# A change to a kernel

A Trainium2 kernel in Tile for eight cores. Each change is traced through the code before it is run; then its result is given, and at the end why.

## The inputs

From the reference program:

~~~python
kernel_name = 'mk_hybrid_d1_jaxref_r4_faa3c6'
~~~

The reference program's inputs, by name, type and shape, before any split over the cores:

~~~text
L0_attn_a_x: bfloat16 [4, 1024, 256]
L0_attn_a_Wq: bfloat16 [256, 256]
L0_attn_a_Wk: bfloat16 [256, 256]
L0_attn_a_Wv: bfloat16 [256, 256]
L0_attn_a_Wbeta: bfloat16 [256, 16]
L0_attn_a_Wg: bfloat16 [256, 256]
L0_attn_a_Wout: bfloat16 [256, 256]
L0_attn_a_ln_g: bfloat16 [256]
L0_attn_a_ln_b: bfloat16 [256]
L0_attn_b_w_q: bfloat16 [256, 256]
L0_attn_b_b_q: bfloat16 [256]
L0_attn_b_w_k: bfloat16 [256, 256]
L0_attn_b_b_k: bfloat16 [256]
L0_attn_b_w_v: bfloat16 [256, 256]
L0_attn_b_b_v: bfloat16 [256]
L0_attn_b_w_out: bfloat16 [256, 256]
L0_attn_b_b_out: bfloat16 [256]
L0_ffn_wf: bfloat16 [256, 256]
L0_ffn_uf: bfloat16 [256, 256]
L0_ffn_bf: bfloat16 [256]
L0_ffn_wi: bfloat16 [256, 256]
L0_ffn_ui: bfloat16 [256, 256]
L0_ffn_bi: bfloat16 [256]
L0_ffn_wc: bfloat16 [256, 256]
L0_ffn_uc: bfloat16 [256, 256]
L0_ffn_bc: bfloat16 [256]
L0_ffn_wo: bfloat16 [256, 256]
L0_ffn_uo: bfloat16 [256, 256]
L0_ffn_bo: bfloat16 [256]
L0_ffn_in_c: bfloat16 [256]
~~~

## The kernel

This version passes the check below. Parts that the changes do not touch are left out, as marked.

~~~python
import numpy as np
from contextlib import ExitStack
from concourse import mybir
import concourse.bass as bass
from concourse.replica_groups import get_cc_xor_peer_info
ALU = mybir.AluOpType
ACT = mybir.ActivationFunctionType
AX = mybir.AxisListType
F32 = mybir.dt.float32
F16 = mybir.dt.float16
BF = mybir.dt.bfloat16
PSUM = bass.MemoryType.PSUM
GROUPS = [list(range(8))]
NR = 9
T = 512
LN_EPS = 1e-5
def input_shard_spec():
    return {
        "L0_attn_a_Wq": (None, "hbm"),
        "L0_attn_a_Wk": (None, "hbm"),
        "L0_attn_a_Wv": (None, "hbm"),
        "L0_attn_a_Wbeta": (None, "hbm"),
    }
# ... lines 24 to 41 left out
    unp = np.zeros((128, 128), np.float32)
    unp[p, nat] = 1.0
# ... lines 44 to 46 left out
        rot = np.zeros((128, 128), np.float32)
        rot[src, p] = 1.0
# ... lines 49 to 56 left out
def kernel(tc, ins, outs):
    nc = tc.nc
    out = outs[0]
    I = {k.replace("L0_", ""): v for k, v in ins.items()}
# ... lines 61 to 64 left out
    with st:
        wp = st.enter_context(tc.tile_pool(name="wp", bufs=1))
        dp = st.enter_context(tc.tile_pool(name="dp", bufs=1, space=bass.MemoryType.DRAM))
        sp = st.enter_context(tc.tile_pool(name="sp", bufs=2))
        pid = nc.sync.partition_id()
        xa = wp.tile([128, 8, 256], BF, name="xa")
# ... lines 71 to 73 left out
        cm = wp.tile([128, len(names), 128], F16, name="cm")
        n0 = 9
        nc.scalar.dma_start(out=cm[:, 0:n0, :], in_=cdram[:, 0:n0, :])
        def C(n):
            return cm[:, names.index(n), :]
        wkqv = {}
        for n in ("Wk", "Wq", "Wv"):
            t = wp.tile([128, 2, 128], BF, name="t" + n)
            nc.scalar.dma_start(out=t[:], in_=I["attn_a_" + n].rearrange("(c p) m -> p c m", p=128))
            u = wp.tile([128, 2, 128], BF, name="u" + n)
            nc.gpsimd.tensor_copy(u[:].rearrange("p c (i h) -> p c i h", h=8), t[:].rearrange("p c (h i) -> p c i h", h=8))
            wkqv[n] = u
        wb_s = wp.tile([128, 2, 8], BF, name="wb_s")
        nc.scalar.dma_start(out=wb_s[:], in_=I["attn_a_Wbeta"].rearrange("(c p) m -> p c m", p=128))
        nc.scalar.dma_start(out=cm[:, n0:, :], in_=cdram[:, n0:, :])
        def load_nat(key, nm):
            t = wp.tile([128, 2, 256], BF, name=nm)
            nc.sync.dma_start(out=t[:], in_=I[key].rearrange("(c p) m -> p c m", p=128))
            return t
        def load_col(key, nm):
            t = wp.tile([128, 2], BF, name=nm)
            nc.sync.dma_start(out=t[:], in_=I[key].rearrange("(c p) -> p c", p=128))
            return t
        fw = {k: load_nat("ffn_" + k, k) for k in ("wi", "wf", "wc", "ui", "uf", "uc", "wo", "uo")}
        inc_ = load_col("ffn_in_c", "inc")
        brow = wp.tile([128, 4, 256], BF, name="brow")
# ... lines 100 to 102 left out
        ones16 = wp.tile([128, T], F16, name="ones16")
        nc.gpsimd.memset(ones16[:], 1.0)
        mhalf = wp.tile([128, 8], F32, name="mhalf")
        nc.gpsimd.memset(mhalf[:], -0.5)
        onesb = wp.tile([128, 1], BF, name="onesb")
        nc.gpsimd.memset(onesb[:], 1.0)
        identb = wp.tile([128, 128], BF, name="identb")
        nc.vector.tensor_copy(identb[:], C("ident"))
        wbr = wp.tile([128, 2, 16, 8], BF, name="wbr")
        nc.vector.tensor_copy(wbr[:], wb_s[:].unsqueeze(2).to_broadcast([128, 2, 16, 8]))
        mm = nc.tensor.matmul
        ACTE = {mybir.EngineType.Activation}
        def ln_stats(src_tiles, tag):
            n = len(src_tiles)
            mv = sp.tile([128, n, 2], F32, name="mv", tag="mv" + tag)
            for j, s in enumerate(src_tiles):
                stt = sp.tile([128, 6], F32, name="stt", tag="stt", bufs=4)
                nc.vector.bn_stats(out=stt[:], in_=s)
                nc.vector.bn_aggr(out=mv[:, j, :], in_=stt[:])
            ve = sp.tile([128, n], F32, name="ve", tag="ve" + tag)
            nc.vector.tensor_scalar(out=ve[:], in0=mv[:, :, 1], scalar1=LN_EPS, scalar2=None, op0=ALU.add)
            rs = sp.tile([128, n], F32, name="rs", tag="rs" + tag)
            nc.gpsimd.tensor_tensor(out=rs[:], in0=ve[:], in1=mhalf[:, 0:n], op=ALU.pow)
            nm = sp.tile([128, n], F32, name="nm", tag="nm" + tag)
            nc.vector.tensor_scalar(out=nm[:], in0=mv[:, :, 0], scalar1=-1.0, scalar2=None, op0=ALU.mult)
            return nm, rs
        def ln_centre(src_tiles, stats, act, unit):
# ... lines 130 to 133 left out
            for j in range(2):
                dg = sp.tile([128, 128], F16, name="dgl", tag="dgl", bufs=4)
# ... lines 136 to 141 left out
        def ln_transposed(xd, pss):
            for xc, dg, ps in zip(*xd, pss):
                for c in range(2):
                    if c == 0:
                        mm(ps[:, c, :], C("e00"), ones16[:, 0:128], start=True, stop=False)
                    mm(ps[:, c, :], xc[:, c * 128:(c + 1) * 128], dg[:], start=(c == 1), stop=True)
        def halves(ps):
            return [ps[:, :, j * 128:(j + 1) * 128] for j in range(2)]
        def a2a(dst, src, pattern, stream, kind="rearrange"):
            with tc.collective(replica_groups=GROUPS, shared_outs=[dst], sems=1, stream=stream) as cc:
                (r,) = cc.sems
                n = cc.remote_dma_broadcast_einops(dst, src, remote_sem=r, **{kind: pattern})
                cc.wait_inc(r, n, acquire=[dst])
        ph1 = ExitStack()
        pp = ph1.enter_context(tc.tile_pool(name="pp", bufs=1, space=PSUM, side="left", reuse_waits="tile"))
        phA = ExitStack()
        pA = phA.enter_context(tc.tile_pool(name="pA", bufs=1, space=PSUM, side="left", reuse_waits="tile"))
        phW = ExitStack()
        pW = phW.enter_context(tc.tile_pool(name="pW", bufs=1, space=PSUM, side="right", reuse_waits="tile"))
        phS = ExitStack()
        sa = phS.enter_context(tc.tile_pool(name="sa", bufs=2, reuse_waits="tile"))
        def bank_of(pool, tag, bufs=1):
            return lambda: pool.tile([128, T], F32, name="b_" + tag, tag=tag, bufs=bufs)[:]
        abank, smbank = bank_of(pA, "A", 2), bank_of(pA, "sm")
        obank, mbank = bank_of(pp, "o"), bank_of(pp, "misc")
        wbank = bank_of(pW, "w", 3)
        x2 = wp.tile([128, 4, 256], F32, name="x2")
        x1 = wp.tile([128, 4, 256], F32, name="x1")
        base = wp.tile([128, 4, 256], F32, name="base")
        kst = {}
        lastact = [None, None]
        lastdve = [None]
        lastth = [None]
        def ln_T(tiles, ps, act):
            n = len(tiles)
            mv = sp.tile([128, n, 2], F32, name="mvA", tag="mvA")
            xcs = []
            for j, t in enumerate(tiles):
                stt = sp.tile([128, 6], F32, name="stt", tag="stt", bufs=4)
                nc.vector.bn_stats(out=stt[:], in_=t)
                nc.vector.bn_aggr(out=mv[:, j, :], in_=stt[:])
                xc = sp.tile([128, 256], F16, name="xcA", tag="xcA", bufs=4)
                if act:
                    nm_ = sp.tile([128, 1], F32, name="nmA", tag="nmA", bufs=4)
                    nc.gpsimd.tensor_scalar(out=nm_[:], in0=mv[:, j, 0:1], scalar1=-1.0, scalar2=None, op0=ALU.mult)
                    nc.scalar.activation(xc[:], t, ACT.Identity, bias=nm_[:])
                else:
                    nc.vector.tensor_scalar(out=xc[:], in0=t, scalar1=mv[:, j, 0:1], scalar2=None, op0=ALU.subtract)
                xcs.append(xc)
            lv = sp.tile([128, n], F32, name="lv", tag="lvA")
            nc.scalar.activation(lv[:], mv[:, :, 1], ACT.Ln, bias=epsc[:])
            rs = sp.tile([128, n], F32, name="rsA", tag="rsA")
            lastact[1] = nc.scalar.activation(rs[:], lv[:], ACT.Exp, scale=-0.5)
            for j in range(n):
                dg = sp.tile([128, 128], F16, name="dgA", tag="dgA", bufs=4)
                if act or j % 2:
                    nc.scalar.mul(dg[:], C("ident"), rs[:, j:j + 1])
                else:
                    nc.vector.tensor_scalar(out=dg[:], in0=C("ident"), scalar1=rs[:, j:j + 1], scalar2=None, op0=ALU.mult)
                for c in range(2):
                    mm(ps(c)[:, j * 128:(j + 1) * 128], xcs[j][:, c * 128:(c + 1) * 128], dg[:], start=True, stop=True)
        def prep_x(tiles, act):
            G3 = [wbank() for _ in range(2)]
            ln_T(tiles, lambda c: G3[c], act)
            xt = sa.tile([128, 2, 512], F16, name="xt", tag="xt")
            (nc.scalar.copy if act else nc.vector.tensor_copy)(xt[:, 0, :], G3[0])
            nc.scalar.copy(xt[:, 1, :], G3[1])
            return xt
        def proj(xt, w, ps):
            for c in range(2):
                mm(ps, w(c), xt[:, c, :], start=(c == 0), stop=(c == 1))
            return ps
        def prep(hf, xt):
            def bank(tag, bufs):
                return wbank() if hf else {"A": abank, "sm": smbank, "o": obank, "misc": mbank}[tag]()
            kp = proj(xt, lambda c: wkqv["Wk"][:, c, :], bank("A", 2))
            def rnorm(ps, n2):
                sq = sa.tile([128, T], BF, name="sq", tag="sqn", bufs=1)
                nc.scalar.activation(sq[:], ps, ACT.Square)
                mm(n2, C("blk"), sq[:], start=True, stop=True)
                ln = sa.tile([128, T], F32, name="lnn", tag="lnn", bufs=1)
                nc.scalar.activation(ln[:], n2, ACT.Ln, scale=float(2.0 ** 20))
                rn = sa.tile([128, T], F32, name="rn", tag="rn", bufs=1)
                lastact[0] = nc.scalar.activation(rn[:], ln[:], ACT.Exp, scale=-0.5, bias=half20[:])
                return rn
            k = sa.tile([128, T], F16, name="k", tag="k")
            q = sa.tile([128, T], F16, name="q", tag="q")
            v = sa.tile([128, T], F16, name="v", tag="v")
            src = {"k": k, "v": v, "q": q}
            rot = {nm: sa.tile([128, NR - 1 - (nm == "v"), T], F16, name="rt" + nm, tag="rt" + nm) for nm in "kqv"}
            dsc = {nm: dp.tile([192, T], F16, name=f"d{nm}{hf}") for nm in "kqv"}
            def spill(nm):
                nc.sync.dma_start(out=dsc[nm][0:128, :], in_=src[nm][:])
                nc.sync.dma_start(out=dsc[nm][128:192, :], in_=src[nm][0:64, :])
            def direct(nm):
                nc.sync.dma_start(out=rot[nm][0:120, 0, :], in_=src[nm][8:128, :])
                nc.sync.dma_start(out=rot[nm][120:128, 0, :], in_=src[nm][0:8, :])
            def fetch(nm, r0, r1):
                base_ = dsc[nm][:, :]
                ap_ = bass.AP(base_.tensor, base_.offset + 8 * r0 * T, [(T, 128), (8 * T, r1 - r0 + 1), (1, T)])
                nc.sync.dma_start(out=rot[nm][:, r0 - 1:r1, :], in_=ap_)
            rk = rnorm(kp, bank("sm", 1))
            nc.vector.scalar_tensor_tensor(out=k[:], in0=rk[:], scalar=1e12, in1=kp, op0=ALU.min, op1=ALU.mult)
            direct("k")
            spill("k")
            bp = proj(xt, lambda c: wbr[:, c].rearrange("p h i -> p (h i)"), bank("misc", 1))
            e = sa.tile([128, T], F32, name="eb", tag="eb", bufs=1)
            nc.scalar.activation(e[:], bp, ACT.Exp, scale=-1.0)
            nc.vector.tensor_scalar(out=e[:], in0=e[:], scalar1=1e30, scalar2=None, op0=ALU.min)
            lb = sa.tile([128, T], F32, name="lb", tag="lb", bufs=1)
            nc.scalar.activation(lb[:], e[:], ACT.Ln, bias=one1[:])
            sb = sa.tile([128, T], F16, name="sb", tag="sb", bufs=1)
            nc.scalar.activation(sb[:], lb[:], ACT.Exp, scale=-0.5, bias=mln2[:])
            kap = sa.tile([128, T], F16, name="kap", tag="kap")
            nc.vector.tensor_tensor(out=kap[:], in0=k[:], in1=sb[:], op=ALU.mult)
            kap2 = sa.tile([128, T], F16, name="kap2", tag="kap2")
            nc.scalar.activation(kap2[:], kap[:], ACT.Square)
            beta = sa.tile([128, T], F32, name="beta", tag="beta", bufs=1)
            nc.scalar.activation(beta[:], lb[:], ACT.Exp, scale=-1.0)
            vp = proj(xt, lambda c: wkqv["Wv"][:, c, :], bank("o", 1))
            nc.vector.tensor_tensor(out=v[:], in0=beta[:], in1=vp, op=ALU.mult)
            direct("v")
            spill("v")
            qp = proj(xt, lambda c: wkqv["Wq"][:, c, :], bank("A", 2))
            rq = rnorm(qp, bank("sm", 1))
            lastdve[0] = nc.vector.scalar_tensor_tensor(out=q[:], in0=rq[:], scalar=1e12, in1=qp, op0=ALU.min, op1=ALU.mult)
            direct("q")
            spill("q")
            fetch("k", 2, 3)
# ... lines 271 to 278 left out
            kst[hf] = (k, q, v, kap, kap2, rot)
        epsc = wp.tile([128, 1], F32, name="epsc")
        nc.vector.memset(epsc[:], LN_EPS)
        one1 = wp.tile([128, 1], F32, name="one1")
        nc.vector.memset(one1[:], 1.0)
        half20 = wp.tile([128, 1], F32, name="half20")
        nc.vector.memset(half20[:], float(0.5 * 20 * np.log(2.0)))
        mln2 = wp.tile([128, 1], F32, name="mln2")
        nc.vector.memset(mln2[:], float(-0.5 * np.log(2.0)))
        slast = wp.tile([128, 16], F32, name="slast")
        oR = [wp.tile([128, 8, 64], BF, name=f"oR{h}") for h in range(2)]
        def scans(hf, mid=()):
            mid = dict(mid)
            k, q, v, kap, kap2, rot = kst[hf]
            Pool, DVE = nc.gpsimd, nc.vector
            kinds = [(r, kd) for r in range(NR) for kd in ((0,) if r in (0, 8) else (0, 1))]
            index = {e: i for i, e in enumerate(kinds)}
            ops = obank()
            As, sqs, Bs, Ps = {}, {}, {}, {}
            def sums(r):
                if 1 <= r < NR:
                    sm = smbank()
                    mm(sm, C(f"ir{r}"), kap[:], start=True, stop=True)
                    sqs[r] = sa.tile([128, T], F16, name="sqA", tag="sqA", bufs=2)
                    nc.scalar.activation(sqs[r][:], sm, ACT.Square)
            def decay(r):
                if r >= NR:
                    return
                A = As[r] = abank()
                mm(A, C("onesrow"), ones16[:], start=True, stop=False)
                if r == 0:
                    mm(A, C("neg2"), kap2[:], start=False, stop=True)
                else:
                    mm(A, C(f"ir{r}"), kap2[:], start=False, stop=False)
                    mm(A, C("neg"), sqs[r][:], start=False, stop=True)
            def rotated(src, r):
                ps = wbank()
                mm(ps, C(f"ir{r}"), src[:], start=True, stop=False)
                mm(ps, C("neg"), src[:], start=False, stop=True)
                return ps
            def opnds(r, kd):
                if r == 0:
                    return k[:], v[:], q[:]
                if kd == 0:
                    return rot["k"][:, r - 1, :], v[:], rot["q"][:, r - 1, :]
                return k[:], rot["v"][:, r - 1, :], q[:]
            def source(r):
                for kd in (0, 1):
                    if (r, kd) in index:
                        kj, vi, _ = opnds(r, kd)
                        early = hf == 0 and r == 2
                        if early:
                            kj, vi = (rotated(k, r), vi) if kd == 0 else (kj, rotated(v, r))
                        B = Bs[r, kd] = sa.tile([128, T], F16, name="B", tag="B", bufs=4)
                        (DVE if r == 0 or early else Pool).tensor_tensor(out=B[:], in0=vi, in1=kj, op=ALU.mult)
            def outputs(r):
                for kd in (0, 1):
                    if (r, kd) in Ps:
                        i = index[r, kd]
                        mm(ops, C("unp") if kd == 0 else C(f"pt{r}"), Ps[r, kd][:], start=(i == 0), stop=(i == 15),
                           skip_group_check=True)
            source(0)
            decay(0)
            sums(1)
            source(1)
            for r in range(NR):
                if r in mid:
                    mid[r]()
                sums(r + 2)
                decay(r + 1)
                here = [kd for kd in (0, 1) if (r, kd) in index]
                for kd in here:
                    i = index[r, kd]
                    S = sa.tile([128, T], BF, name="S", tag="S", bufs=4)
                    init = 0.0 if hf == 0 else slast[:, i:i + 1]
                    nc.vector.tensor_tensor_scan(out=S[:], data0=As[r], data1=Bs[r, kd][:], initial=init, op0=ALU.mult, op1=ALU.add)
                    if hf == 0:
                        nc.scalar.copy(slast[:, i:i + 1], S[:, T - 1:T])
                    P_ = Ps[r, kd] = sa.tile([128, T], BF, name="Pt", tag="Pt", bufs=4)
                    eng = Pool if (kd == 0 and r % 2 == 1 and (hf or r > 2)) else DVE
                    eng.tensor_tensor(out=P_[:], in0=S[:], in1=opnds(r, kd)[2], op=ALU.mult)
                source(r + 2)
                outputs(r - 1)
            outputs(NR - 1)
            oT = sa.tile([128, 8, 64], BF, name="oT", tag="oT")
            nc.scalar.copy(oT[:].rearrange("p r (j s) -> p j r s", j=2), ops.rearrange("p (j r s) -> p j r s", j=2, r=8))
            a2a(oR[hf][:], oT[:], "R p S f -> S p R f", f"o{hf}")
        fT = {}
        late = {}
        def weights():
            for n, scl in (("wi", .5), ("wf", .5), ("wc", 1.), ("ui", .25), ("uf", .25), ("uc", .5), ("wo", 1.), ("uo", .5)):
                ps = mbank().rearrange("p (a b) -> p a b", a=2)
                gi = ("wi", "wf", "wc", "wo").index(n) if n[0] == "w" else -1
                for ki in range(2):
                    for km in range(2):
                        o_ = ps[:, ki, km * 128:(km + 1) * 128]
                        mm(o_, fw[n][:, km, ki * 128:(ki + 1) * 128], identb[:], start=True, stop=(gi < 0))
                        if gi >= 0:
                            mm(o_, fw[n][:, km, 0:1].to_broadcast([128, 128]), C("neg"), start=False, stop=(ki == 1))
                            if ki == 0:
                                mm(o_, C("e00"), brow[:, gi, km * 128:(km + 1) * 128], start=False, stop=True)
                t = wp.tile([128, 2, 256], F16, name="wT" + n)
                nc.scalar.mul(t[:], ps, scl)
                fT[n] = t
            def without0(nm, raw, row):
                ps = mbank().rearrange("p (a b) -> p a b", a=2)
                for c in range(2):
                    mm(ps[:, c, :], C("neg"), raw[:, c, :], start=True, stop=False)
                    mm(ps[:, c, :], C("onesrow"), raw[:, 0, :], start=False, stop=True)
                t = wp.tile([128, 2, 256], F16, name=nm)
                nc.scalar.mul(t[:], ps, -1.0)
                row(t[0:1, 0, :])
                return t
            ps = mbank().rearrange("p (a b) -> p a b", a=2)
            for c in range(2):
                for e in range(2):
                    mm(ps[:, c, :], aw["q"][:, e, c * 128:(c + 1) * 128], aw["k"][:, e, :], start=(e == 0), stop=(e == 1))
            nb = wp.tile([128, 2], F32, name="nb")
            nc.scalar.mul(nb[:], ps[:, :, 0], -1.0 / 16)
            Mr = wp.tile([128, 2, 256], F16, name="Mr")
            for c in range(2):
                nc.scalar.activation(Mr[:, c, :], ps[:, c, :], ACT.Identity, scale=1.0 / 16, bias=nb[:, c:c + 1])
            def mrow(dst):
                ps = mbank()[0:1, 0:256]
                for e in range(2):
                    mm(ps, abq[:, e:e + 1], aw["k"][:, e, :], start=(e == 0), stop=(e == 1))
                nb2 = wp.tile([128, 1], F32, name="nb2")
                nc.scalar.mul(nb2[0:1, :], ps[:, 0:1], -1.0 / 16)
                nc.scalar.activation(dst, ps, ACT.Identity, scale=1.0 / 16, bias=nb2[0:1, :])
            late["M"] = without0("M", Mr, mrow)
            ps = mbank().rearrange("p (a b) -> p a b", a=2)
            for e in range(2):
                for f in range(2):
                    mm(ps[:, e, f * 128:(f + 1) * 128], aw["out"][:, f, e * 128:(e + 1) * 128], identb[:], start=True, stop=True)
            woT = wp.tile([128, 2, 256], BF, name="woT")
            nc.scalar.copy(woT[:], ps)
            ps = mbank().rearrange("p (a b) -> p a b", a=2)
            for c in range(2):
                for e in range(2):
                    mm(ps[:, c, :], aw["v"][:, e, c * 128:(c + 1) * 128], woT[:, e, :], start=(e == 0), stop=(e == 1))
            Vr = wp.tile([128, 2, 256], F16, name="Vr")
            nc.scalar.copy(Vr[:], ps)
            def vrow(dst):
                ps = mbank()[0:1, 0:256]
                mm(ps, identb[:, 0:1], bob[:], start=True, stop=False)
                for e in range(2):
                    mm(ps, abv[:, e:e + 1], woT[:, e, :], start=False, stop=(e == 1))
                nc.scalar.copy(dst, ps)
            late["Mvo"] = without0("Mvo", Vr, vrow)
        gate = {}
        c0T = wp.tile([128, 2, 64], F16, name="c0T")
        nc.gpsimd.tensor_scalar(out=c0T[:], in0=inc_[:].unsqueeze(2).to_broadcast([128, 2, 64]), scalar1=2.0, scalar2=None, op0=ALU.mult)
        g1 = wp.tile([128, 2, 512], F16, name="g1")
        gate["g1"] = g1
        lngf = wp.tile([128, 2], F32, name="lngf")
        lnbf = wp.tile([128, 2], F32, name="lnbf")
        xg = [wp.tile([128, 8, 4, 32], F16, name=f"xg{h}") for h in range(2)]
        def send_x(hf, xt):
            a2a(xg[hf][:], xt[:].rearrange("p c (j r s) -> p (c j) r s", j=2, r=8), "R p a S s -> S p R a s", f"g{hf}")
        def gates(hf):
            if hf == 0:
                nc.gpsimd.tensor_scalar(out=lngf[:], in0=lng[:], scalar1=0.5, scalar2=None, op0=ALU.mult)
                nc.gpsimd.tensor_scalar(out=lnbf[:], in0=lnb[:], scalar1=0.5, scalar2=None, op0=ALU.mult)
            xv = xg[hf][:].rearrange("p (b q) (c j) s -> p q c j b s", q=2, c=2)
            ps = wbank().rearrange("p (c n) -> p c n", c=2)
            for c in range(2):
                for e in range(2):
                    mm(ps[:, c, :], wg[:, e, c * 128:(c + 1) * 128], xv[:, 0, e], start=(e == 0), stop=(e == 1))
            th = sa.tile([128, 2, 256], F16, name="thg", tag="thg", bufs=1)
            nc.scalar.activation(th[:], ps, ACT.Tanh, scale=0.5)
            hh = sa.tile([128, 2, 256], F16, name="hh", tag="hh", bufs=1)
            nc.scalar.copy(hh[:], ps)
            sg = sa.tile([128, 2, 256], F16, name="sg", tag="sg", bufs=1)
            nc.gpsimd.tensor_tensor(out=sg[:], in0=th[:], in1=hh[:], op=ALU.mult)
            nc.gpsimd.tensor_tensor(out=sg[:], in0=sg[:], in1=hh[:], op=ALU.add)
            g2 = sa.tile([128, 2, 256], BF, name="g2", tag="g2", bufs=1)
            for c in range(2):
                nc.scalar.mul(g1[:, c, hf * 256:(hf + 1) * 256], sg[:, c, :], lngf[:, c:c + 1])
                nc.scalar.mul(g2[:, c, :], sg[:, c, :], lnbf[:, c:c + 1])
            ps = wbank().rearrange("p (a b) -> p a b", a=2)
            for j in range(2):
                jj = 2 * hf + j
                for c in range(2):
                    mm(ps[:, j, :], g2[:, c, j * 128:(j + 1) * 128], wout[:, c, :], start=(c == 0), stop=False)
                mm(ps[:, j, :], identb[:], xs[:, jj, :], start=False, stop=True)
            nc.scalar.copy(base[:, 2 * hf:2 * hf + 2, :], ps)
        order = ((0, "wi", "ui"), (1, "wf", "uf"), (2, "wc", "uc"))
        def ffn_first(pool, nm):
            g = pool(nm)
            for gi, w, u in order:
                for m in range(2):
                    for e in range(2):
                        mm(g[:, 2 * gi + m], fT[u][:, e, m * 128:(m + 1) * 128], c0T[:, e, :],
                           start=(gi == 0 and m == 0 and e == 0), stop=False, skip_group_check=True)
            return g
        def ffn(xt, g, pool, hbank, nm, emit):
            xv = xt.rearrange("p e (j t n) -> p e t j n", j=2, t=4)
            cT = c0T
            for t in range(4):
# ... lines 478 to 491 left out
                th = sp.tile([128, 6, 64], F16, name="th", tag="th" + nm)
                lastth[0] = nc.scalar.activation(th[:], g[:], ACT.Tanh)
                fc = sp.tile([128, 2, 64], F16, name="fc", tag="fc" + nm)
                nc.vector.scalar_tensor_tensor(out=fc[:], in0=th[:, 2:4, :], scalar=1.0, in1=cT[:], op0=ALU.add, op1=ALU.mult)
                ig = sp.tile([128, 2, 64], F16, name="ig", tag="ig" + nm)
                nc.vector.scalar_tensor_tensor(out=ig[:], in0=th[:, 0:2, :], scalar=1.0, in1=th[:, 4:6, :], op0=ALU.add, op1=ALU.mult)
                cT = sp.tile([128, 2, 64], F16, name="cT", tag="cT" + nm)
                nc.vector.scalar_tensor_tensor(out=cT[:], in0=fc[:], scalar=0.5, in1=ig[:], op0=ALU.mult, op1=ALU.add)
                if t == 3:
                    cd = sp.tile([128, 2, 2, 4, 32], F16, name="cd", tag="cd" + nm)
# ... lines 502 to 513 left out
            for j in range(2):
                hs = sp.tile([128, 256], F32, name="hs", tag="hs", bufs=4)
                nc.scalar.activation(hs[:], ps[:, j, :], ACT.Tanh)
                emit(j, hs)
        def run(*gens):
            gens = list(gens)
            while gens:
                for g_ in list(gens):
                    try:
                        next(g_)
                    except StopIteration:
                        gens.remove(g_)
        snd = [[wp.tile([128, 8, 32, 2], F16, name=f"snd{h}{j}") for j in range(2)] for h in range(2)]
        rcv = [[wp.tile([128, 8, 32, 2], F16, name=f"rcv{h}{j}") for j in range(2)] for h in range(2)]
        xu = [[wp.tile([128, 256], F16, name=f"xu{h}{j}") for j in range(2)] for h in range(2)]
# ... lines 529 to 532 left out
        def gbank(pool):
            return lambda nm: pool.tile([128, 6, 64], F32, name="g", tag="g" + nm, bufs=2)
        def mbank2():
            return pools["m"].tile([128, 2, 256], F32, name="m2", tag="m", bufs=1)[:]
        def stage_b(hf):
            mb = obank if hf else mbank
            def m2():
                return mb().rearrange("p (a b) -> p a b", a=2)
# ... lines 541 to 545 left out
            sq = s2.tile([128, 2, 256], BF, name="sqo", tag=f"sqo{hf}", bufs=1)
            nc.scalar.activation(sq[:], d, ACT.Square)
            z = s2.tile([128, 2, 256], BF, name="z", tag=f"z{hf}", bufs=1)
# ... lines 549 to 554 left out
            ve = sp.tile([128, 2], F32, name="ve2", tag="ve2")
            nc.vector.tensor_scalar(out=ve[:], in0=vps, scalar1=1.0 / 256, scalar2=LN_EPS, op0=ALU.mult, op1=ALU.add)
            rs = sp.tile([128, 2], F32, name="rs2", tag="rs2")
# ... lines 558 to 576 left out
            xt = s2.tile([128, 2, 256], F16, name="xt1", tag=f"xt1{hf}", bufs=1)
            nc.scalar.copy(xt[:], xtp)
            def emit(j, hs):
                nc.vector.tensor_tensor(out=x2[:, 2 * hf + j, :], in0=x1[:, 2 * hf + j, :], in1=hs[:], op=ALU.add)
# ... lines 581 to 599 left out
        qt = [wp.tile([128, 2, 256], F16, name=f"qt{h}") for h in range(2)]
        V = wp.tile([128, 8, 258], F16, name="V")
        nc.gpsimd.memset(V[:, :, 256:257], 1.0)
        nc.scalar.preload_act_table_set("natural_log_exp_and_others")
        xt0 = prep_x([xa[:, j, :] for j in range(4)], False)
        prep(0, xt0)
        send_x(0, xt0)
# ... lines 607 to 609 left out
        bob = wp.tile([128, 256], BF, name="bob")
        nc.sync.dma_start(out=bob[:], in_=I["attn_b_b_out"].rearrange("(o m) -> o m", o=1).to_broadcast([128, 256]))
        xs = wp.tile([128, 4, 256], BF, name="xs")
# ... lines 613 to 620 left out
        def second():
            with tc.issue_after(lastdve[0].ins):
                xt1_ = prep_x([xa[:, 4 + j, :] for j in range(4)], True)
            prep(1, xt1_)
            send_x(1, xt1_)
        def third():
            with tc.issue_after(lastact[0].ins), tc.issue_after(lastact[1].ins):
                nc.scalar.preload_act_table_set("exp_and_others")
                gates(0)
                gates(1)
        ph0 = ExitStack()
        phSC, phT, phM, phG = ExitStack(), ExitStack(), ExitStack(), ExitStack()
        def swap():
            phW.close()
            pools["m"] = phM.enter_context(tc.tile_pool(name="pm2", bufs=1, space=PSUM, side="right", reuse_waits="tile"))
            gpool[0] = gbank(ph0.enter_context(tc.tile_pool(name="pg0", bufs=1, space=PSUM, side="right", reuse_waits="tile")))
        scans(0, {2: second})
        scans(1, {1: third, 3: swap, 4: weights})
        phA.close()
        phS.close()
        s2 = st.enter_context(tc.tile_pool(name="s2", bufs=2, reuse_waits="tile"))
        phG1 = ExitStack()
        gpool[1] = gbank(phG1.enter_context(tc.tile_pool(name="pg1", bufs=1, space=PSUM, side="left", reuse_waits="tile")))
        eT = s2.tile([128, 8, 512], F16, name="eT", bufs=1)
        x3 = s2.tile([128, 4, 256], F32, name="x3", bufs=1)
        ysnd = [s2.tile([128, 2, 256], F16, name=f"ysnd{h}", bufs=1) for h in range(2)]
        yrc = [s2.tile([128, 2, 256], F16, name=f"yrc{h}", bufs=1) for h in range(2)]
        G = [s2.tile([128, 8, 256], BF, name=f"G{j}", bufs=1) for j in range(4)]
        obs = [s2.tile([128, 256], BF, name=f"ob{j}", bufs=1) for j in range(4)]
        ov = out.rearrange("b (j r s) d -> b j s r d", r=8, s=32)
        mx_t, yps_t = {}, {}
        def zbank():
            return pools["z"].tile([128, 512], F32, name="z", tag="z", bufs=5)[:]
        def zbank2():
            return zbank().rearrange("p (a b) -> p a b", a=2)
        def q_proj(hf):
            for c in range(2):
                ps = zbank()[:, 0:256]
                for j in range(2):
                    qv = rcv[hf][j][:].rearrange("p r (u w) c -> p c u r w", u=2)
                    for e in range(2):
                        mm(ps[:, j * 128:(j + 1) * 128], late["M"][:, e, c * 128:(c + 1) * 128], qv[:, e, 0], start=(e == 0), stop=(e == 1))
                (nc.scalar.copy if c else nc.vector.tensor_copy)(qt[hf][:, c, :], ps)
        def keys(kc, e):
            return rcv[kc // 4][kc // 2 % 2][:].rearrange("p r s k -> p (r s) k")[:, (kc % 2) * 128:(kc % 2 + 1) * 128, e]
        def scores(qi, hk):
            hq, jq = qi // 2, qi % 2
            ps = zbank()
            for j in range(2):
                for e in range(2):
                    mm(ps[:, j * 256:(j + 1) * 256], qt[hq][:, e, jq * 128:(jq + 1) * 128],
                       rcv[hk][j][:].rearrange("p r s k -> p (r s) k")[:, :, e], start=(e == 0), stop=(e == 1))
            if hq not in mx_t:
                mx_t[hq] = s2.tile([128, 2, 2], F32, name="mx", tag="mx")
            nc.vector.tensor_reduce(out=mx_t[hq][:, hk, jq:jq + 1], in_=ps, axis=AX.X, op=ALU.max, negate=True)
        def row(h):
            m = s2.tile([128, 2], F16, name="mxa", tag="mxa")
            nc.vector.tensor_tensor(out=m[:], in0=mx_t[h][:, 0, :], in1=mx_t[h][:, 1, :], op=ALU.min)
            return m
        def row2(h, m):
            ps = zbank()
            for jq in range(2):
                mm(ps[0:1, jq * 128:(jq + 1) * 128], m[:, jq:jq + 1], C("ident"), start=True, stop=True)
            nc.scalar.copy(qt[h][0:1, 0, :], ps[0:1, 0:256])
        def v_proj(k2):
            ps = zbank2()
            for j in range(2):
                for e in range(2):
                    mm(ps[:, j, :], keys(2 * k2 + j, e), late["Mvo"][:, e, :], start=(e == 0), stop=(e == 1))
            nc.scalar.copy(V[:, 2 * k2:2 * k2 + 2, 0:256], ps)
        def expT(h, k2):
            ps = zbank2()
            for j in range(2):
                for e in range(2):
                    mm(ps[:, j, :], keys(2 * k2 + j, e), qt[h][:, e, :], start=(e == 0), stop=(e == 1))
            nc.scalar.activation(eT[:, 2 * k2:2 * k2 + 2, h * 256:(h + 1) * 256], ps, ACT.Exp)
        def pv(qi):
            yps_t[qi] = pools["z"].tile([128, 512], F32, name="yps", tag="y", bufs=2)
            for kc in range(8):
                mm(yps_t[qi][:, 0:257], eT[:, kc, qi * 128:(qi + 1) * 128], V[:, kc, 0:257], start=(kc == 0), stop=(kc == 7))
            rv = s2.tile([128, 1], F32, name="rv", tag="rv")
            nc.vector.reciprocal(rv[:], yps_t[qi][:, 256:257])
            nc.vector.tensor_scalar(out=ysnd[qi // 2][:, qi % 2, :], in0=yps_t[qi][:, 0:256], scalar1=rv[:], scalar2=None, op0=ALU.mult)
        def yout(h):
            a2a(yrc[h][:].rearrange("p j f -> p (j f)"), ysnd[h][:].rearrange("p j f -> p (j f)"), "R (S p) f -> S (R p) f", f"y{h}")
        def post(h):
# ... lines 707 to 717 left out
            xt = s2.tile([128, 2, 256], F16, name="xt3", tag=f"xt3{h}", bufs=1)
            nc.scalar.copy(xt[:], xtp)
            yield
            def emit2(j, hs):
                j = 2 * h + j
                nc.vector.tensor_tensor(out=obs[j][:], in0=x3[:, j, :], in1=hs[:], op=ALU.add)
            yield from ffn(xt[:], g, gp, zbank2, f"b{h}", emit2)
        def warm(n, bank):
            w_ = bank()
            for _ in range(n):
                mm(w_, C("ident"), ones16[:], start=True, stop=True)
        def step(*gens):
            for g_ in gens:
                next(g_, None)
# ... lines 732 to 734 left out
        with tc.manual_schedule(engines={mybir.EngineType.PE, mybir.EngineType.Activation, mybir.EngineType.DVE}):
# ... lines 736 to 758 left out
            pools["z"] = phSC.enter_context(tc.tile_pool(name="pz", bufs=1, space=PSUM, side="left", reuse_waits="tile"))
# ... lines 760 to 819 left out
~~~

## The check

Each version is built for the chip and then run in the instruction-level simulator with its race detector on. The run must end, and the outputs must be finite and agree with the reference within bounds. A version can fail by a data race, a semaphore race, a deadlock, NaN or inf, wrong values, a read of memory that it has not written, or a refusal by the build. The simulator fills memory that was never written with NaN and refuses most reads of bytes that still belong to an earlier tile. Tile gives a tile its slot at its first write; tiles of one tag take their slots in the order in which the code first writes them, while other ready work may be reordered; a deadlock over slots is found when the kernel is built.

## Change 1, to the kernel above

~~~diff
--- before.py
+++ after.py
@@ -172,57 +172,70 @@
         lastact = [None, None]
         lastdve = [None]
         lastth = [None]
-        def ln_T(tiles, ps, act):
+        xts = {}
+        def prep_x(hf, tiles, act):
             n = len(tiles)
             mv = sp.tile([128, n, 2], F32, name="mvA", tag="mvA")
-            xcs = []
+            nms = []
             for j, t in enumerate(tiles):
                 stt = sp.tile([128, 6], F32, name="stt", tag="stt", bufs=4)
                 nc.vector.bn_stats(out=stt[:], in_=t)
                 nc.vector.bn_aggr(out=mv[:, j, :], in_=stt[:])
-                xc = sp.tile([128, 256], F16, name="xcA", tag="xcA", bufs=4)
                 if act:
                     nm_ = sp.tile([128, 1], F32, name="nmA", tag="nmA", bufs=4)
                     nc.gpsimd.tensor_scalar(out=nm_[:], in0=mv[:, j, 0:1], scalar1=-1.0, scalar2=None, op0=ALU.mult)
-                    nc.scalar.activation(xc[:], t, ACT.Identity, bias=nm_[:])
+                    nms.append(nm_)
+                if j == 1:
+                    yield
+            yield
+            xcs, dgs = [], []
+            for j, t in enumerate(tiles):
+                xc = sp.tile([128, 256], F16, name="xcA", tag="xcA", bufs=4)
+                if act:
+                    nc.scalar.activation(xc[:], t, ACT.Identity, bias=nms[j][:])
                 else:
                     nc.vector.tensor_scalar(out=xc[:], in0=t, scalar1=mv[:, j, 0:1], scalar2=None, op0=ALU.subtract)
                 xcs.append(xc)
             lv = sp.tile([128, n], F32, name="lv", tag="lvA")
             nc.scalar.activation(lv[:], mv[:, :, 1], ACT.Ln, bias=epsc[:])
             rs = sp.tile([128, n], F32, name="rsA", tag="rsA")
-            lastact[1] = nc.scalar.activation(rs[:], lv[:], ACT.Exp, scale=-0.5)
+            nc.scalar.activation(rs[:], lv[:], ACT.Exp, scale=-0.5)
             for j in range(n):
                 dg = sp.tile([128, 128], F16, name="dgA", tag="dgA", bufs=4)
                 if act or j % 2:
                     nc.scalar.mul(dg[:], C("ident"), rs[:, j:j + 1])
                 else:
                     nc.vector.tensor_scalar(out=dg[:], in0=C("ident"), scalar1=rs[:, j:j + 1], scalar2=None, op0=ALU.mult)
+                dgs.append(dg)
+            yield
+            G3 = [wbank() for _ in range(2)]
+            for j in range(n):
                 for c in range(2):
-                    mm(ps(c)[:, j * 128:(j + 1) * 128], xcs[j][:, c * 128:(c + 1) * 128], dg[:], start=True, stop=True)
-        def prep_x(tiles, act):
-            G3 = [wbank() for _ in range(2)]
-            ln_T(tiles, lambda c: G3[c], act)
-            xt = sa.tile([128, 2, 512], F16, name="xt", tag="xt")
+                    mm(G3[c][:, j * 128:(j + 1) * 128], xcs[j][:, c * 128:(c + 1) * 128], dgs[j][:], start=True, stop=True)
+            xt = xts[hf] = sa.tile([128, 2, 512], F16, name="xt", tag="xt")
             (nc.scalar.copy if act else nc.vector.tensor_copy)(xt[:, 0, :], G3[0])
             nc.scalar.copy(xt[:, 1, :], G3[1])
-            return xt
         def proj(xt, w, ps):
             for c in range(2):
                 mm(ps, w(c), xt[:, c, :], start=(c == 0), stop=(c == 1))
             return ps
-        def prep(hf, xt):
+        def prep(hf):
+            xt = xts[hf]
             def bank(tag, bufs):
                 return wbank() if hf else {"A": abank, "sm": smbank, "o": obank, "misc": mbank}[tag]()
-            kp = proj(xt, lambda c: wkqv["Wk"][:, c, :], bank("A", 2))
-            def rnorm(ps, n2):
+            def square(ps):
                 sq = sa.tile([128, T], BF, name="sq", tag="sqn", bufs=1)
                 nc.scalar.activation(sq[:], ps, ACT.Square)
+                return sq
+            def norm2(sq):
+                n2 = bank("sm", 1)
                 mm(n2, C("blk"), sq[:], start=True, stop=True)
+                return n2
+            def rnorm(n2):
                 ln = sa.tile([128, T], F32, name="lnn", tag="lnn", bufs=1)
                 nc.scalar.activation(ln[:], n2, ACT.Ln, scale=float(2.0 ** 20))
                 rn = sa.tile([128, T], F32, name="rn", tag="rn", bufs=1)
-                lastact[0] = nc.scalar.activation(rn[:], ln[:], ACT.Exp, scale=-0.5, bias=half20[:])
+                nc.scalar.activation(rn[:], ln[:], ACT.Exp, scale=-0.5, bias=half20[:])
                 return rn
             k = sa.tile([128, T], F16, name="k", tag="k")
             q = sa.tile([128, T], F16, name="q", tag="q")
@@ -240,31 +253,42 @@
                 base_ = dsc[nm][:, :]
                 ap_ = bass.AP(base_.tensor, base_.offset + 8 * r0 * T, [(T, 128), (8 * T, r1 - r0 + 1), (1, T)])
                 nc.sync.dma_start(out=rot[nm][:, r0 - 1:r1, :], in_=ap_)
-            rk = rnorm(kp, bank("sm", 1))
-            nc.vector.scalar_tensor_tensor(out=k[:], in0=rk[:], scalar=1e12, in1=kp, op0=ALU.min, op1=ALU.mult)
-            direct("k")
-            spill("k")
+            kap = sa.tile([128, T], F16, name="kap", tag="kap")
+            kap2 = sa.tile([128, T], F16, name="kap2", tag="kap2")
+            kst[hf] = (k, q, v, kap, kap2, rot)
+            kp = proj(xt, lambda c: wkqv["Wk"][:, c, :], bank("A", 2))
+            sq = square(kp)
             bp = proj(xt, lambda c: wbr[:, c].rearrange("p h i -> p (h i)"), bank("misc", 1))
             e = sa.tile([128, T], F32, name="eb", tag="eb", bufs=1)
             nc.scalar.activation(e[:], bp, ACT.Exp, scale=-1.0)
+            yield
+            n2 = norm2(sq)
             nc.vector.tensor_scalar(out=e[:], in0=e[:], scalar1=1e30, scalar2=None, op0=ALU.min)
+            rk = rnorm(n2)
             lb = sa.tile([128, T], F32, name="lb", tag="lb", bufs=1)
             nc.scalar.activation(lb[:], e[:], ACT.Ln, bias=one1[:])
             sb = sa.tile([128, T], F16, name="sb", tag="sb", bufs=1)
             nc.scalar.activation(sb[:], lb[:], ACT.Exp, scale=-0.5, bias=mln2[:])
-            kap = sa.tile([128, T], F16, name="kap", tag="kap")
-            nc.vector.tensor_tensor(out=kap[:], in0=k[:], in1=sb[:], op=ALU.mult)
-            kap2 = sa.tile([128, T], F16, name="kap2", tag="kap2")
-            nc.scalar.activation(kap2[:], kap[:], ACT.Square)
             beta = sa.tile([128, T], F32, name="beta", tag="beta", bufs=1)
             nc.scalar.activation(beta[:], lb[:], ACT.Exp, scale=-1.0)
+            yield
+            nc.vector.scalar_tensor_tensor(out=k[:], in0=rk[:], scalar=1e12, in1=kp, op0=ALU.min, op1=ALU.mult)
+            direct("k")
+            spill("k")
+            nc.vector.tensor_tensor(out=kap[:], in0=k[:], in1=sb[:], op=ALU.mult)
+            nc.scalar.activation(kap2[:], kap[:], ACT.Square)
             vp = proj(xt, lambda c: wkqv["Wv"][:, c, :], bank("o", 1))
+            yield
             nc.vector.tensor_tensor(out=v[:], in0=beta[:], in1=vp, op=ALU.mult)
             direct("v")
             spill("v")
             qp = proj(xt, lambda c: wkqv["Wq"][:, c, :], bank("A", 2))
-            rq = rnorm(qp, bank("sm", 1))
-            lastdve[0] = nc.vector.scalar_tensor_tensor(out=q[:], in0=rq[:], scalar=1e12, in1=qp, op0=ALU.min, op1=ALU.mult)
+            sq = square(qp)
+            n2 = norm2(sq)
+            yield
+            rq = rnorm(n2)
+            yield
+            nc.vector.scalar_tensor_tensor(out=q[:], in0=rq[:], scalar=1e12, in1=qp, op0=ALU.min, op1=ALU.mult)
             direct("q")
             spill("q")
             fetch("k", 2, 3)
@@ -276,7 +300,6 @@
             fetch("k", 6, 8)
             fetch("v", 6, 7)
             fetch("q", 6, 8)
-            kst[hf] = (k, q, v, kap, kap2, rot)
         epsc = wp.tile([128, 1], F32, name="epsc")
         nc.vector.memset(epsc[:], LN_EPS)
         one1 = wp.tile([128, 1], F32, name="one1")
@@ -287,13 +310,12 @@
         nc.vector.memset(mln2[:], float(-0.5 * np.log(2.0)))
         slast = wp.tile([128, 16], F32, name="slast")
         oR = [wp.tile([128, 8, 64], BF, name=f"oR{h}") for h in range(2)]
-        def scans(hf, mid=()):
-            mid = dict(mid)
+        def scans(hf):
             k, q, v, kap, kap2, rot = kst[hf]
             Pool, DVE = nc.gpsimd, nc.vector
             kinds = [(r, kd) for r in range(NR) for kd in ((0,) if r in (0, 8) else (0, 1))]
             index = {e: i for i, e in enumerate(kinds)}
-            ops = obank()
+            ops = []
             As, sqs, Bs, Ps = {}, {}, {}, {}
             def sums(r):
                 if 1 <= r < NR:
@@ -330,38 +352,53 @@
                         if early:
                             kj, vi = (rotated(k, r), vi) if kd == 0 else (kj, rotated(v, r))
                         B = Bs[r, kd] = sa.tile([128, T], F16, name="B", tag="B", bufs=4)
-                        (DVE if r == 0 or early else Pool).tensor_tensor(out=B[:], in0=vi, in1=kj, op=ALU.mult)
+                        (DVE if hf == 0 and r == 0 or early else Pool).tensor_tensor(out=B[:], in0=vi, in1=kj, op=ALU.mult)
+            onpool = {(r, 0) for r in (range(2, 7) if hf else range(3, 8))}
+            Ss = {}
             def outputs(r):
+                if not ops:
+                    ops.append(obank())
                 for kd in (0, 1):
                     if (r, kd) in Ps:
                         i = index[r, kd]
-                        mm(ops, C("unp") if kd == 0 else C(f"pt{r}"), Ps[r, kd][:], start=(i == 0), stop=(i == 15),
+                        mm(ops[0], C("unp") if kd == 0 else C(f"pt{r}"), Ps[r, kd][:], start=(i == 0), stop=(i == 15),
                            skip_group_check=True)
+            def scan(r, kd):
+                if (r, kd) not in index:
+                    return
+                i = index[r, kd]
+                S = Ss[r, kd] = sa.tile([128, T], BF, name="S", tag="S", bufs=4)
+                init = 0.0 if hf == 0 else slast[:, i:i + 1]
+                nc.vector.tensor_tensor_scan(out=S[:], data0=As[r], data1=Bs[r, kd][:], initial=init, op0=ALU.mult, op1=ALU.add)
+                if hf == 0:
+                    nc.scalar.copy(slast[:, i:i + 1], S[:, T - 1:T])
+            def product(r, kd):
+                if (r, kd) in index:
+                    P_ = Ps[r, kd] = sa.tile([128, T], BF, name="Pt", tag="Pt", bufs=6)
+                    (Pool if (r, kd) in onpool else DVE).tensor_tensor(out=P_[:], in0=Ss[r, kd][:], in1=opnds(r, kd)[2], op=ALU.mult)
             source(0)
             decay(0)
             sums(1)
             source(1)
+            yield
             for r in range(NR):
-                if r in mid:
-                    mid[r]()
                 sums(r + 2)
                 decay(r + 1)
-                here = [kd for kd in (0, 1) if (r, kd) in index]
-                for kd in here:
-                    i = index[r, kd]
-                    S = sa.tile([128, T], BF, name="S", tag="S", bufs=4)
-                    init = 0.0 if hf == 0 else slast[:, i:i + 1]
-                    nc.vector.tensor_tensor_scan(out=S[:], data0=As[r], data1=Bs[r, kd][:], initial=init, op0=ALU.mult, op1=ALU.add)
-                    if hf == 0:
-                        nc.scalar.copy(slast[:, i:i + 1], S[:, T - 1:T])
-                    P_ = Ps[r, kd] = sa.tile([128, T], BF, name="Pt", tag="Pt", bufs=4)
-                    eng = Pool if (kd == 0 and r % 2 == 1 and (hf or r > 2)) else DVE
-                    eng.tensor_tensor(out=P_[:], in0=S[:], in1=opnds(r, kd)[2], op=ALU.mult)
+                scan(r, 0)
+                product(r - 1, 0)
+                scan(r, 1)
+                if hf == 0 and r == 0:
+                    yield
+                product(r - 1, 1)
                 source(r + 2)
-                outputs(r - 1)
+                outputs(r - 2)
+                yield
+            product(NR - 1, 0)
+            outputs(NR - 2)
             outputs(NR - 1)
             oT = sa.tile([128, 8, 64], BF, name="oT", tag="oT")
-            nc.scalar.copy(oT[:].rearrange("p r (j s) -> p j r s", j=2), ops.rearrange("p (j r s) -> p j r s", j=2, r=8))
+            nc.scalar.copy(oT[:].rearrange("p r (j s) -> p j r s", j=2), ops[0].rearrange("p (j r s) -> p j r s", j=2, r=8))
+            yield
             a2a(oR[hf][:], oT[:], "R p S f -> S p R f", f"o{hf}")
         fT = {}
         late = {}
@@ -380,6 +417,7 @@
                 t = wp.tile([128, 2, 256], F16, name="wT" + n)
                 nc.scalar.mul(t[:], ps, scl)
                 fT[n] = t
+                yield
             def without0(nm, raw, row):
                 ps = mbank().rearrange("p (a b) -> p a b", a=2)
                 for c in range(2):
@@ -405,19 +443,23 @@
                 nb2 = wp.tile([128, 1], F32, name="nb2")
                 nc.scalar.mul(nb2[0:1, :], ps[:, 0:1], -1.0 / 16)
                 nc.scalar.activation(dst, ps, ACT.Identity, scale=1.0 / 16, bias=nb2[0:1, :])
+            yield
             late["M"] = without0("M", Mr, mrow)
+            yield
             ps = mbank().rearrange("p (a b) -> p a b", a=2)
             for e in range(2):
                 for f in range(2):
                     mm(ps[:, e, f * 128:(f + 1) * 128], aw["out"][:, f, e * 128:(e + 1) * 128], identb[:], start=True, stop=True)
             woT = wp.tile([128, 2, 256], BF, name="woT")
             nc.scalar.copy(woT[:], ps)
+            yield
             ps = mbank().rearrange("p (a b) -> p a b", a=2)
             for c in range(2):
                 for e in range(2):
                     mm(ps[:, c, :], aw["v"][:, e, c * 128:(c + 1) * 128], woT[:, e, :], start=(e == 0), stop=(e == 1))
             Vr = wp.tile([128, 2, 256], F16, name="Vr")
             nc.scalar.copy(Vr[:], ps)
+            yield
             def vrow(dst):
                 ps = mbank()[0:1, 0:256]
                 mm(ps, identb[:, 0:1], bob[:], start=True, stop=False)
@@ -446,15 +488,14 @@
                     mm(ps[:, c, :], wg[:, e, c * 128:(c + 1) * 128], xv[:, 0, e], start=(e == 0), stop=(e == 1))
             th = sa.tile([128, 2, 256], F16, name="thg", tag="thg", bufs=1)
             nc.scalar.activation(th[:], ps, ACT.Tanh, scale=0.5)
-            hh = sa.tile([128, 2, 256], F16, name="hh", tag="hh", bufs=1)
-            nc.scalar.copy(hh[:], ps)
+            yield
             sg = sa.tile([128, 2, 256], F16, name="sg", tag="sg", bufs=1)
-            nc.gpsimd.tensor_tensor(out=sg[:], in0=th[:], in1=hh[:], op=ALU.mult)
-            nc.gpsimd.tensor_tensor(out=sg[:], in0=sg[:], in1=hh[:], op=ALU.add)
+            nc.vector.scalar_tensor_tensor(out=sg[:], in0=th[:], scalar=1.0, in1=ps, op0=ALU.add, op1=ALU.mult)
             g2 = sa.tile([128, 2, 256], BF, name="g2", tag="g2", bufs=1)
             for c in range(2):
                 nc.scalar.mul(g1[:, c, hf * 256:(hf + 1) * 256], sg[:, c, :], lngf[:, c:c + 1])
                 nc.scalar.mul(g2[:, c, :], sg[:, c, :], lnbf[:, c:c + 1])
+            yield
             ps = wbank().rearrange("p (a b) -> p a b", a=2)
             for j in range(2):
                 jj = 2 * hf + j
@@ -601,9 +642,11 @@
         V = wp.tile([128, 8, 258], F16, name="V")
         nc.gpsimd.memset(V[:, :, 256:257], 1.0)
         nc.scalar.preload_act_table_set("natural_log_exp_and_others")
-        xt0 = prep_x([xa[:, j, :] for j in range(4)], False)
-        prep(0, xt0)
-        send_x(0, xt0)
+        run(prep_x(0, [xa[:, j, :] for j in range(4)], False))
+        prep0 = prep(0)
+        for _ in range(5):
+            next(prep0)
+        send_x(0, xts[0])
         aw = {k: load_nat("attn_b_w_" + k, "aw" + k) for k in ("q", "k", "v", "out")}
         abq = load_col("attn_b_b_q", "abq")
         abv = load_col("attn_b_b_v", "abv")
@@ -618,24 +661,59 @@
         wout = load_nat("attn_a_Wout", "wout")
         lng = load_col("attn_a_ln_g", "lng")
         lnb = load_col("attn_a_ln_b", "lnb")
-        def second():
-            with tc.issue_after(lastdve[0].ins):
-                xt1_ = prep_x([xa[:, 4 + j, :] for j in range(4)], True)
-            prep(1, xt1_)
-            send_x(1, xt1_)
-        def third():
-            with tc.issue_after(lastact[0].ins), tc.issue_after(lastact[1].ins):
-                nc.scalar.preload_act_table_set("exp_and_others")
-                gates(0)
-                gates(1)
         ph0 = ExitStack()
         phSC, phT, phM, phG = ExitStack(), ExitStack(), ExitStack(), ExitStack()
         def swap():
             phW.close()
             pools["m"] = phM.enter_context(tc.tile_pool(name="pm2", bufs=1, space=PSUM, side="right", reuse_waits="tile"))
             gpool[0] = gbank(ph0.enter_context(tc.tile_pool(name="pg0", bufs=1, space=PSUM, side="right", reuse_waits="tile")))
-        scans(0, {2: second})
-        scans(1, {1: third, 3: swap, 4: weights})
+        def step(*gens):
+            for g_ in gens:
+                next(g_, None)
+        s0, s1 = None, None
+        engines = {mybir.EngineType.PE, mybir.EngineType.Activation, mybir.EngineType.DVE, mybir.EngineType.Pool}
+        with tc.manual_schedule(engines=engines):
+            s0 = scans(0)
+            px, w = prep_x(1, [xa[:, 4 + j, :] for j in range(4)], True), weights()
+            step(s0)
+            step(s0)
+            step(prep0)
+            step(s0)
+            step(px)
+            step(s0, px)
+            step(w)
+            step(s0, px)
+            step(s0, px)
+            p1 = prep(1)
+            step(s0, p1)
+            send_x(1, xts[1])
+            step(s0, p1)
+            step(s0, p1)
+            step(w)
+            step(s0, p1)
+            step(p1)
+            step(s0, p1)
+            step(w)
+            s1 = scans(1)
+            step(s1)
+            step(s0)
+            step(s1)
+            step(s0)
+            nc.scalar.preload_act_table_set("exp_and_others")
+            gs = [gates(0), gates(1)]
+            step(w)
+            step(s1, gs[0], w)
+            step(s1, gs[0], w, w)
+            step(s1, gs[0], gs[1], w)
+            step(s1, gs[1], w, w)
+            step(s1, gs[1], w)
+            swap()
+            step(s1, w, w)
+            step(s1, w)
+            step(s1)
+            run(w)
+            step(s1)
+            step(s1)
         phA.close()
         phS.close()
         s2 = st.enter_context(tc.tile_pool(name="s2", bufs=2, reuse_waits="tile"))
@@ -726,9 +804,6 @@
             w_ = bank()
             for _ in range(n):
                 mm(w_, C("ident"), ones16[:], start=True, stop=True)
-        def step(*gens):
-            for g_ in gens:
-                next(g_, None)
         g0, g1 = stage_b(0), stage_b(1)
         step(g0)
         step(g0)
~~~

### Trace

1. Hunks in order.
- `ln_T` and `prep_x` become one generator that fills `xts[hf]`. Tags mvA, stt, xcA, nmA, lvA, rsA, dgA, w, xt. The writes to `lastact` go.
- `prep` becomes a generator. `rnorm` is split into `square`, `norm2`, `rnorm`; the K, beta, V, Q order moves, and `kst[hf]` is set early.
- `scans` becomes a generator. Products lag by one r and outputs by two; Pt goes 4 to 6; `ops` is lazy; B for hf 1, r 0 moves to Pool; `onpool` is new.
- `weights` gains yields. `gates` gains yields, loses `hh`, and `sg` becomes one DVE op.
- Driver: `prep0` gets five `next` calls, then an explicit list runs under `manual_schedule` with Pool included. `step` moves up.

2. Do the generators run out at the right calls? `prep_x` has yields at j == 1, after the loop, and after `dgs`; the fourth call writes `xts[1]`. `px` is stepped once alone, then three times with s0: four calls. `p1 = prep(1)` is created after that, and its `xt = xts[hf]` runs only at its first `next`. `prep` has five yields; `p1` gets six calls, `prep0` five plus one. All complete.

3. s0 yields: preamble 1, the middle of r 0 is 2, end of r 0 is 3, r 1 to r 8 are 4 to 11, after oT 12, and a2a runs at call 13. Listed s0 steps: two, one after `prep0`, four with px (r 1) and the next two px lines (r 2, r 3), then with p1 r 4, 5, 6, 7, 8, then two more: 13. s1 has no middle yield: preamble, r 0 to r 8, oT, a2a is 12. Its steps: two alone, five with gates, two after `swap()` with w, one alone, two after `run(w)`: 12. Each gates generator takes three calls, all before `swap()` closes pW. `run(w)` drains whatever remains of `weights`.

4. Is q read before it is written? `kst[0]` holds the tile before `q[:]` is written. The first reader in `scans` is `product(0, 0)`, emitted at r 1 (s0 call 4). `step(prep0)`, which writes q and issues `direct("q")`, stands between calls 2 and 3. `source(1)` in the preamble reads `rot["k"]` and `rot["v"]` at index 0; `direct("k")` ran in `prep0`'s third call and `direct("v")` in its fourth. Producers therefore precede readers.

5. Slot A has two buffers: kp, qp, A0, A1. A1 is first written by `decay(1)` in s0 call 2, while qp's last reader, `in1=qp` on DVE, is emitted afterwards in `step(prep0)`. Does this close a cycle? PE stops at A1. DVE has only `scan(0, 0)` ahead of the q product; that needs A0 (kp's slot, freed by k's product earlier) and B(0,0), both emitted before. The q product also needs `rq`, from `prep0`'s fifth call on ACT. ACT's Square for `sqs[2]` needs `sums(2)`, which PE issues before `decay(1)`. Nothing the q product needs lies behind A1 on PE, so DVE frees qp and PE proceeds. The per-engine orders contain no cycle. Whether the builder's manual mode keeps order per engine or globally is not printed; the `engines=` argument indicates the former.

6. Later A slots: `decay(r + 1)` takes A(r-1), whose scans were emitted in the previous trip. At the handover, s1's A0 takes A7 (scanned at s0 call 10) and A1 takes A8 (call 11). The sm bank: each Square follows its matmul before the next `sums`; n2 of q is read by Ln in `prep0`'s fifth call, ahead of `sums(1)`.

7. B has four slots. First trip: B00, B10, B11, B20, then B21 takes B00 after `scan(0, 0)`. Middle trip r 4: `source(6)` takes the slots of B40 and B41, whose scans stand above it. Last: r 8 sources nothing, and s1's preamble writes three when all of s0's B have been scanned.

S has four slots: at `scan(r, 1)` the live tiles are S(r-1,1), S(r,0) and the new one, with S(r-1,0)'s product already emitted. Pt has six: at `product(r-1, 1)` at most P(r-2) and P(r-1) are unread, four tiles; `outputs(r-3)` went out a trip before. Pool's products and sources need only DVE scans from the same or earlier trips. These counts fit.

8. The w bank has three buffers. Sequence: G3 pair, two rotated operands at r 0, G3 pair of px, kp, bp, n2, vp, qp, n2, then the gates. At vp, kp's reader stands earlier in the same p1 call. At qp, v's product precedes it; n2 then has a free slot beside qp. qp is read in p1's sixth call, before gates. Nothing waits on a later release here.

9. The o bank has one buffer: vp, then s0's `ops[0]`, first written at `outputs(0)` in r 2; s1's first write comes at its r 2, call 4, after s0's oT copy in call 12. The early `obank()` at r 0 takes no slot. The misc bank: bp of hf 0 is read by Exp before any `weights` step; each weights bank is read by ACT before the next is written, and inside `without0` the scaled copy comes before `row`.

10. Are the accumulation indices right? There are 16 kinds. `outputs(0)` carries i 0 first with start; `outputs(7)` and `outputs(8)` follow the loop, and i 15 is (8,0), whose product is emitted just before. Nothing is skipped: r 8 does `outputs(6)`.

11. `sg` is (th + 1) times ps, equal to the former th·hh + hh. One PSUM input on DVE with an SBUF one is within the Trainium skill's PSUM page limit of one PSUM tensor input. Pool's new multiply for B (hf 1, r 0) reads v and k, both SBUF, so GpSimd meets no PSUM there.

12. Activation tables: the exp set is preloaded after `p1` ends, so no Ln follows in the printed segment; Tanh comes after it. On ACT's manual order this holds without the removed `issue_after`. The ScalarE page lists tanh in `exp_and_others`.

13. Collectives stay in the order g0, g1, o0, o1, each on its own stream, identically on every core, with every send ahead of its own wait. gates(1) reads `xg[1]` after `send_x(1)`, through `acquire=[dst]`.

14. Names: `g1` is rebound by `g0, g1 = stage_b(0), stage_b(1)`, but both gates are exhausted earlier and `gate["g1"]` keeps the tile. `lastact` and `lastdve` stay None; no printed line still reads them, and lines left out cannot be judged. Space: Pt adds 2 KiB per partition, `hh` frees 1 KiB; the total cannot be formed.

15. Weighing: no certain fault was found. The riskiest access is A1 taking qp's PSUM bank before qp's reader in code order; the DVE line `in1=qp`, which waits on nothing behind A1, closes it. The residual risks are a build deadlock there and an unseen use of `lastact`. A pass is forecast.

Verdict before the run: it passes the check (chance of passing: 75 in 100).

### Result

The version passed the check.

## Why change 1 passed

A near version deadlocked:

~~~text
concourse.bass_interp.DeadlockException: Deadlock detected!
Tile b_sm_353 (needed by I-354, InstMatmult from kernel.py::323) is waiting for a slot of tag 'sm' of pool 'pA' (bufs=1); all of that tag's slots are held by b_sm_312.
If the tiles on a line above must be live at the same time, raise bufs= for their tag or give some of them another tag.
Core 0, ins I-356, InstActivation from kernel.py::325 deadlocked waiting for instruction I-354, InstMatmult from kernel.py::323 to complete in instruction I-356
Core 0, ins I-362, InstMatmult from kernel.py::323 deadlocked waiting for instruction I-354, InstMatmult from kernel.py::323 to start in instruction I-362
[cut]
~~~

From that version to this one:

~~~diff
--- before.py
+++ after.py
@@ -645,5 +645,5 @@
         run(prep_x(0, [xa[:, j, :] for j in range(4)], False))
         prep0 = prep(0)
-        for _ in range(4):
+        for _ in range(5):
             next(prep0)
         send_x(0, xts[0])
@@ -678,5 +678,4 @@
             step(s0)
             step(s0)
-            step(prep0)
             step(prep0)
             step(s0)
~~~

The tightest place is tag `sm` of `pA`, which has one bank. In `prep0` the fourth call writes `n2 = norm2(sq)` for q into it, and only the fifth call emits its last reader, the Ln inside `rq = rnorm(n2)`. The first `step(s0)` then runs `sums(1)`, whose `smbank()` needs that bank and whose Square is an ACT instruction.

`for _ in range(5):` puts the Ln ahead of the block, so ACT's manual order does not hold it behind that Square, the bank frees, and `sums(1)` starts.

With `range(4)` the Ln came from a `step(prep0)` after two `step(s0)`. `manual_schedule` names PE and Activation, so their order follows the code. The message says `b_sm_353`, needed by I-354, waits for the slot held by `b_sm_312`. By the hunk headers, lines 323 and 325 are the matmul and the Square in `sums`; no later `sums` can be stuck first, so I-354 is that of `sums(1)` and the holder is the tag's tile before it, q's `n2`. I-356, its Square, waits for I-354; the Ln stands behind it on ACT. I-362, a matmul of the same line (likely `sums(2)`), waits for I-354 to start. The slot rule comes from the message; the reader's place comes from the code.

In the kernel before the change, `rnorm` issued matmul, Ln and Exp together, and `prep(0, xt0)`, the only user of `sm` besides the scans, ran before `scans(0, ...)` was called.

On a chip. No chip run of this version is shown, and a pass in the simulator leaves that open.

The trace in hindsight. The forecast was right. Step 6 decided it: Ln reads q's `n2` "in `prep0`'s fifth call, ahead of `sums(1)`", exactly the line the near version moved. Step 15 ranked the A1/qp bank as riskiest instead; the pass shows no cycle there either.

Step 3's "four with px (r 1)" is wrong as a count: it is s0's fourth call, and three s0 steps run with px; the total of 13 stands. Step 5 is false in "DVE has only `scan(0, 0)` ahead": the multiply of `source(0)` is ahead too, which is harmless. Step 7 is false in "need only DVE scans": Pool sources and products also read `rot` tiles loaded by DMA, and the sources k or v.

Step 5's reading of manual order was a guess; the near run fits it. Steps 12 and 14 leave unseen lines open; the pass settles the doubt about `lastact`.

To carry over. When a generator is split so that a write to a one-buffer PSUM tag and its last reader fall in different steps under a manual schedule, check that the reader is emitted on its engine before any instruction that depends on the tag's next tile.
